# A change to a kernel

A Trainium2 kernel in raw Bass. Each change is traced through the code before it is run; then its result is given, and at the end why.

## The inputs

From the reference program:

~~~python
kernel_name = 'mk_xattn_ffn_d1_seqx_r8_1d4a5e'
~~~

The reference program's inputs, by name, type and shape:

~~~text
x: float32 [4, 256, 128]
ctx_768: float32 [4, 512, 96]
L0_xattn_Wq: float32 [128, 1024]
L0_xattn_Wk: float32 [96, 1024]
L0_xattn_Wv: float32 [96, 1024]
L0_xattn_Wo: float32 [1024, 128]
L0_xattn_bo: float32 [128]
L0_ffn_router_w: float32 [8, 128]
L0_ffn_router_b: float32 [8]
L0_ffn_w1: float32 [8, 128, 512]
L0_ffn_b1: float32 [8, 512]
L0_ffn_w2: float32 [8, 512, 128]
L0_ffn_b2: float32 [8, 128]
L0_ffn_gamma: float32 [128]
L0_ffn_beta: float32 [128]
~~~

## The kernel

This version passes the check below.

~~~python
from contextlib import ExitStack
import concourse.bass as bass
from concourse import mybir
ALU = mybir.AluOpType
ACT = mybir.ActivationFunctionType
F32 = mybir.dt.float32
F32R = mybir.dt.float32r
AX_X = mybir.AxisListType.X
EPS = 1e-5
def xattn_ffn_kernel(nc, x, ctxT, Wq, Wk, Wv, Wo, bo, w1, b1T, w2, b2, gamma, beta, out):
    P = 128
    N, D = x.shape
    C, NKB = ctxT.shape
    INNER = Wq.shape[1]
    DH = 64
    H = INNER // DH
    F = w1.shape[1]
    B = 4
    NQ, NK = N // B, NKB // B
    PAIRS = H // 2
    UNITS = B * PAIRS
    QT, KT, TT = NQ // P, NK // P, NQ // P
    NT = N // P
    FC = F // P
    LN_GROUPS = ((0, 2), (2, 6), (6, 8))
    HALF = INNER // 2
    SCALE = DH ** -0.5
    assert D == P and NK == 512 and QT == 2 and KT == 4 and FC == 4 and PAIRS == 8 and C <= P
    with ExitStack() as ctx:
        def sb(name, shape, dt=F32):
            return ctx.enter_context(nc.sbuf_tensor(name, shape, dt))
        def bank(name):
            return ctx.enter_context(nc.psum_tensor(name, [P, 512], F32))
        def sem(name):
            return ctx.enter_context(nc.semaphore(name))
        x_sb = sb("x_sb", [P, NT, D])
        wq_sb = sb("wq_sb", [D, INNER])
        wk_sb = sb("wk_sb", [C, INNER])
        ctx_sb = sb("ctx_sb", [C, NKB])
        wv_sb = sb("wv_sb", [C, INNER])
        wo_sb = sb("wo_sb", [P, PAIRS, D])
        w1_sb = sb("w1_sb", [D, F])
        w2_sb = sb("w2_sb", [P, FC, D])
        b1_sb = sb("b1_sb", [P, FC])
        rows = sb("rows", [P, 4, D])
        bo_b, b2_b, gamma_b, beta_b = (rows[:, k, :] for k in range(4))
        ctx_hi, ctx_lo = sb("ctx_hi", [C, NKB], F32R), sb("ctx_lo", [C, NKB], F32R)
        wv_hi, wv_lo = sb("wv_hi", [C, INNER], F32R), sb("wv_lo", [C, INNER], F32R)
        wq_hi, wq_lo = sb("wq_hi", [D, INNER], F32R), sb("wq_lo", [D, INNER], F32R)
        wk_hi, wk_lo = sb("wk_hi", [C, INNER], F32R), sb("wk_lo", [C, INNER], F32R)
        xnT_hi, xnT_lo = sb("xnT_hi", [D, N], F32R), sb("xnT_lo", [D, N], F32R)
        q_hh = sb("q_hh", [P, 2, 2, NQ], F32R)
        k_hl = sb("k_hl", [P, 2, 2, NK], F32R)
        q_lo = sb("q_lo", [P, 2, NQ], F32R)
        cv_hi = [sb(f"cv_hi{h}", [C, NK], F32R) for h in range(2)]
        cv_lo = [sb(f"cv_lo{h}", [C, NK], F32R) for h in range(2)]
        ident = sb("ident", [P, P])
        xn = sb("xn", [P, NT, D])
        values = sb("values", [P, KT, INNER])
        probs = sb("probs", [P, 4, NK])
        probsT = sb("probsT", [P, 2, 2, KT, NQ])
        negmax = sb("negmax", [P, 2, 4])
        den = sb("den", [P, 2, 4])
        rden = sb("rden", [P, 2, 4])
        attnT = sb("attnT", [P, 2, NQ])
        neghalf, eps = sb("neghalf", [P, NT]), sb("eps", [P, NT])
        st1, mv1 = sb("st1", [P, NT, 6]), sb("mv1", [P, NT, 2])
        ve1, rs1 = sb("ve1", [P, NT]), sb("rs1", [P, NT])
        st2, mv2 = sb("st2", [P, TT, 6]), sb("mv2", [P, TT, 2])
        ve2, rs2 = sb("ve2", [P, TT]), sb("rs2", [P, TT])
        st3, mv3 = sb("st3", [P, TT, 6]), sb("mv3", [P, TT, 2])
        ve3, rs3 = sb("ve3", [P, TT]), sb("rs3", [P, TT])
        carrier2, carrier3 = sb("carrier2", [P, 1]), sb("carrier3", [P, 1])
        credits = sb("credits", [P, 4])
        xbo = sb("xbo", [P, NT, D])
        x2 = sb("x2", [P, TT, D])
        x2b = sb("x2b", [P, TT, D])
        t_sb = sb("t_sb", [P, TT, D])
        tb2 = sb("tb2", [P, TT, D])
        tT = sb("tT", [D, NQ])
        hid = sb("hid", [P, FC, NQ])
        y_sb = sb("y_sb", [P, TT, D])
        yg = sb("yg", [P, TT, D])
        out_sb = sb("out_sb", [P, NT, D])
        score_bank = [bank(f"score_bank{i}") for i in range(2)]
        ptr_bank = bank("ptr_bank")
        pv_bank = bank("pv_bank")
        q_bank, k_bank = bank("q_bank"), bank("k_bank")
        v_bank = bank("v_bank")
        tail_bank = (*score_bank, q_bank, k_bank)
        wo_bank = bank("wo_bank")
        ld_x0, ld_x1, ld_wq, ld_wk, ld_wv = sem("ld_x0"), sem("ld_x1"), sem("ld_wq"), sem("ld_wk"), sem("ld_wv")
        ld_ctx0, ld_ctx1 = sem("ld_ctx0"), sem("ld_ctx1")
        ld_wo, ld_ffn, ld_rows = sem("ld_wo"), sem("ld_ffn"), sem("ld_rows")
        ld_cv = [sem("ld_cv0"), sem("ld_cv1")]
        consts_made = sem("consts_made")
        ctx_hi_made, ctx_lo_made = sem("ctx_hi_made"), sem("ctx_lo_made")
        ctx_rest = sem("ctx_rest")
        wk_hi_made, wk_lo_made = sem("wk_hi_made"), sem("wk_lo_made")
        wq_hi_made, wq_lo_made = sem("wq_hi_made"), sem("wq_lo_made")
        wv_hi_made, wv_lo_made = sem("wv_hi_made"), sem("wv_lo_made")
        w_rest = sem("w_rest")
        ln1_stats, ln1_aggr, ln1_eps, ln1_rstd = sem("ln1_stats"), sem("ln1_aggr"), sem("ln1_eps"), sem("ln1_rstd")
        xn_made, xT_done, xT_hi_made, xT_lo_made = sem("xn_made"), sem("xT_done"), sem("xT_hi_made"), sem("xT_lo_made")
        xbo_made = sem("xbo_made")
        q_done, q_hi_made, q_lo_made = sem("q_done"), sem("q_hi_made"), sem("q_lo_made")
        q_doubled = [sem("q_doubled0"), sem("q_doubled1")]
        k_done, k_hi_made, k_lo_made = sem("k_done"), sem("k_hi_made"), sem("k_lo_made")
        v_done, v_kept = sem("v_done"), sem("v_kept")
        scored, maxed, exped = sem("scored"), sem("maxed"), sem("exped")
        rden_made, normed, transposed = sem("rden_made"), sem("normed"), sem("transposed")
        ptr_kept = sem("ptr_kept")
        pv_done, attn_kept, wo_done = sem("pv_done"), sem("attn_kept"), sem("wo_done")
        ln2_stats, ln2_aggr, ln2_eps, ln2_rstd = (sem(s) for s in ("ln2_stats", "ln2_aggr", "ln2_eps", "ln2_rstd"))
        t_made, tb2_made = sem("t_made"), sem("tb2_made")
        ffn_done = sem("ffn_done")
        ffn_kept = sem("ffn_kept")
        y_made, ln3_stats, ln3_aggr, ln3_eps, ln3_rstd = (sem(s) for s in ("y_made", "ln3_stats", "ln3_aggr", "ln3_eps", "ln3_rstd"))
        wo_kept = sem("wo_kept")
        x2b_made, yg_made = sem("x2b_made"), sem("yg_made")
        out_made, stored = sem("out_made"), sem("stored")
        tail_hid = sem("tail_hid")
        tail_relu = [sem("tail_relu_act"), sem("tail_relu_dve")]
        def cols(b, n):
            return slice(b * n, b * n + n) if isinstance(b, int) else bass.ds(b * n, n)
        def after(b):
            return nc.s_assert_within(b + 1, 1, B - 1,
                                      skip_runtime_bounds_check_because="used only where b < B - 1")
        def before(b):
            return (b * (B - 1)) // B
        def when(eng, holds, cond, emit):
            if holds:
                emit()
            else:
                with eng.If(cond()):
                    emit()
        block = ctx.enter_context(nc.Block())
        @block.sync
        def _(sp):
            xt = x.rearrange("(t p) d -> p t d", p=P)
            sp.dma_start(x_sb[:, 0:TT, :], xt[:, 0:TT, :]).then_inc(ld_x0, 16)
            sp.dma_start(wk_sb[:, :], Wk).then_inc(ld_wk, 16)
            sp.dma_start(wv_sb[:, :], Wv).then_inc(ld_wv, 16)
            sp.dma_start(x_sb[:, TT:NT, :], xt[:, TT:NT, :]).then_inc(ld_x1, 16)
            def double_queries(u, par):
                sp.wait_ge(q_hi_made, u + 1)
                for h in range(2):
                    src, dst = slice(h * DH, h * DH + DH), slice(DH - h * DH, P - h * DH)
                    sp.dma_start(q_hh[dst, par, h, :].bitcast(F32), q_hh[src, par, h, :].bitcast(F32)).then_inc(q_doubled[par], 16)
            def move_context(half, bb):
                for dst, src in ((cv_hi[half], ctx_hi), (cv_lo[half], ctx_lo)):
                    sp.dma_start(dst[:, :].bitcast(F32), src[:, cols(bb, NK)].bitcast(F32)).then_inc(ld_cv[half], 16)
            double_queries(0, 0)
            double_queries(1, 1)
            for k, row in enumerate((bo, b2, gamma, beta)):
                sp.dma_start(rows[:, k, :], row.partition_broadcast(P)).then_inc(ld_rows, 16)
            sp.wait_ge(ctx_hi_made, 1)
            sp.wait_ge(ctx_lo_made, 1)
            move_context(1, 0)
            sp.dma_start(w1_sb[:, :], w1).then_inc(ld_ffn, 16)
            sp.dma_start(w2_sb[:, :, :], w2.rearrange("(c p) d -> p c d", p=P)).then_inc(ld_ffn, 16)
            sp.dma_start(b1_sb[:, :], b1T).then_inc(ld_ffn, 16)
            def store(fb):
                sp.dma_start(out[cols(fb, NQ), :].rearrange("(t p) d -> p t d", p=P),
                             out_sb[:, cols(fb, TT), :]).then_inc(stored, 16)
            with sp.Fori(0, B) as b:
                for p in range(PAIRS):
                    when(sp, p < PAIRS - 2, lambda: b < B - 1,
                         lambda: double_queries(b * PAIRS + p + 2, p % 2))
                    if p == 2:
                        with sp.If(b < B - 1):
                            sp.wait_ge(ctx_rest, b * 2 + 2)
                            sp.wait_ge(v_done, b * 8 + 4)
                            move_context(0, after(b))
                    if p == 4:
                        with sp.If(b < B - 1):
                            sp.wait_ge(v_done, b * 8 + 8)
                            move_context(1, after(b))
                    if p == 1:
                        with sp.If(b > 1):
                            sp.wait_ge(out_made, before(b) * TT + 1)
                            store(before(before(b)))
            sp.wait_ge(out_made, (B - 1) * TT + 1)
            store(B - 2)
            for t in range((B - 1) * TT, NT):
                sp.wait_ge(out_made, t + 2)
                sp.dma_start(out[t * P:t * P + P, :], out_sb[:, t, :]).then_inc(stored, 16)
            sp.wait_ge(stored, 16 * (B - 1 + TT))
        @block.gpsimd
        def _(pool):
            nc.gpsimd.memset(ident[:, :], 0.0).then_inc(consts_made, 1)
            nc.gpsimd.memset(neghalf[:, :], -0.5).then_inc(consts_made, 1)
            nc.gpsimd.memset(eps[:, :], EPS).then_inc(consts_made, 1)
            pool.wait_ge(consts_made, 3)
            nc.gpsimd.affine_select(out=ident[:, :], in_=ident[:, :], compare_op=ALU.not_equal, fill=1.0,
                                    base=0, pattern=[[-1, P]], channel_multiplier=1).then_inc(consts_made, 1)
            def rstd1(g):
                tiles = slice(*LN_GROUPS[g])
                pool.wait_ge(ln1_aggr, tiles.stop)
                nc.gpsimd.tensor_tensor(ve1[:, tiles], mv1[:, tiles, 1], eps[:, tiles], ALU.add).then_inc(ln1_eps, 1)
                pool.wait_ge(ln1_eps, g + 1)
                nc.gpsimd.tensor_tensor(rs1[:, tiles], ve1[:, tiles], neghalf[:, tiles], ALU.pow).then_inc(ln1_rstd, 1)
            def split(hi, lo, full, s_made, base):
                nc.gpsimd.tensor_copy(hi, full).then_inc(s_made, 1)
                pool.wait_ge(s_made, base + 1)
                nc.gpsimd.tensor_tensor(lo, full, hi.bitcast(F32), ALU.subtract).then_inc(s_made, 1)
            rstd1(0)
            upper = slice(HALF, INNER)
            pool.wait_ge(ld_wv, 16)
            split(wv_hi[:, upper], wv_lo[:, upper], wv_sb[:, upper], w_rest, 0)
            rstd1(1)
            rstd1(2)
            pool.wait_ge(ld_wk, 16)
            split(wk_hi[:, upper], wk_lo[:, upper], wk_sb[:, upper], w_rest, 2)
            pool.wait_ge(ld_wq, 16)
            split(wq_hi[:, upper], wq_lo[:, upper], wq_sb[:, upper], w_rest, 4)
            pool.wait_ge(ld_ctx1, 16)
            for b in range(1, B):
                c = cols(b, NK)
                split(ctx_hi[:, c], ctx_lo[:, c], ctx_sb[:, c], ctx_rest, 2 * b - 2)
            pool.wait_ge(ld_rows, 4 * 16)
            pool.wait_ge(ld_x0, 16)
            pool.wait_ge(ld_x1, 16)
            nc.gpsimd.tensor_tensor(xbo[:, :, :], x_sb[:, :, :],
                                    bo_b.unsqueeze(1).to_broadcast([P, NT, D]), ALU.add).then_inc(xbo_made, 1)
            def per_tile(row):
                return row.unsqueeze(1).to_broadcast([P, TT, D])
            with pool.Fori(0, B) as b:
                pool.wait_ge(ln2_aggr, b * TT + TT)
                nc.gpsimd.tensor_tensor(ve2[:, :], mv2[:, :, 1], eps[:, 0:TT], ALU.add).then_inc(ln2_eps, 1)
                pool.wait_ge(ln2_eps, b + 1)
                nc.gpsimd.tensor_tensor(rs2[:, :], ve2[:, :], neghalf[:, 0:TT], ALU.pow).then_inc(ln2_rstd, 1)
                nc.gpsimd.tensor_tensor(x2b[:, :, :], x2[:, :, :], per_tile(beta_b), ALU.add).then_inc(x2b_made, 1)
                pool.wait_ge(t_made, b * TT + TT)
                nc.gpsimd.tensor_tensor(tb2[:, :, :], t_sb[:, :, :], per_tile(b2_b), ALU.add).then_inc(tb2_made, 1)
                pool.wait_ge(ln3_aggr, b * TT + TT)
                nc.gpsimd.tensor_tensor(ve3[:, :], mv3[:, :, 1], eps[:, 0:TT], ALU.add).then_inc(ln3_eps, 1)
                pool.wait_ge(ln3_eps, b + 1)
                nc.gpsimd.tensor_tensor(rs3[:, :], ve3[:, :], neghalf[:, 0:TT], ALU.pow).then_inc(ln3_rstd, 1)
        @block.scalar
        def _(act):
            act.dma_start(ctx_sb[:, 0:NK], ctxT[:, 0:NK]).then_inc(ld_ctx0, 16)
            act.dma_start(wq_sb[:, :], Wq).then_inc(ld_wq, 16)
            act.dma_start(ctx_sb[:, NK:NKB], ctxT[:, NK:NKB]).then_inc(ld_ctx1, 16)
            act.dma_start(wo_sb[:, :, :], Wo.rearrange("(q p) d -> p q d", p=P)).then_inc(ld_wo, 16)
            def keep_xT_hi(g, src):
                lo, hi = LN_GROUPS[g]
                act.wait_ge(xT_done, g + 1)
                nc.scalar.activation(xnT_hi[:, lo * P:hi * P], src[:, 0:(hi - lo) * P], ACT.Copy).then_inc(xT_hi_made, 1)
            def keep_q_hi(u, par, src=q_bank):
                act.wait_ge(q_done, u + 1)
                for h in range(2):
                    r = slice(h * DH, h * DH + DH)
                    ins = nc.scalar.activation(q_hh[r, par, h, :], src[r, 0:NQ], ACT.Copy, scale=SCALE)
                ins.then_inc(q_hi_made, 1)
            def keep_k_hi(u, par, src=k_bank):
                act.wait_ge(k_done, u + 1)
                for h in range(2):
                    r = slice(h * DH, h * DH + DH)
                    ins = nc.scalar.activation(k_hl[r, par, h, :], src[r, :], ACT.Copy)
                ins.then_inc(k_hi_made, 1)
            def keep_values(n, half, kt, src=v_bank):
                act.wait_ge(v_done, n + 1)
                nc.scalar.activation(values[:, kt, half * HALF:half * HALF + HALF], src[:, :],
                                     ACT.Copy).then_inc(v_kept, 1)
            def exp_tile(n, par, i):
                act.wait_ge(maxed, n + 1)
                nc.scalar.activation(probs[:, i, :], score_bank[i % 2][:, :], ACT.Exp, bias=negmax[:, par, i:i + 1],
                                     accum_out=den[:, par, i:i + 1]).then_inc(exped, 1)
            def keep_transposed(n, par, i):
                h, qt = i // QT, i % QT
                act.wait_ge(transposed, n + 1)
                nc.scalar.activation(probsT[:, par, h, :, qt * P:qt * P + P],
                                     ptr_bank[:, :].rearrange("k (t q) -> k t q", t=KT),
                                     ACT.Copy).then_inc(ptr_kept, 1)
            def keep_tT(fb):
                act.wait_ge(ffn_done, fb * 4 + 1)
                nc.scalar.activation(tT[:, :], v_bank[:, 0:NQ], ACT.Copy).then_inc(ffn_kept, 1)
            def keep_hidden(fb, k):
                act.wait_ge(ffn_done, fb * 4 + 2 + k)
                for j in range(2):
                    c = 2 * k + j
                    ins = nc.scalar.activation(hid[:, c, :], v_bank[:, j * NQ:j * NQ + NQ], ACT.Relu,
                                               bias=b1_sb[:, c:c + 1])
                ins.then_inc(ffn_kept, 1)
            def high_half(hi, full, s_loaded, s_made):
                act.wait_ge(s_loaded, 16)
                nc.scalar.activation(hi, full, ACT.Copy).then_inc(s_made, 1)
            high_half(ctx_hi[:, 0:NK], ctx_sb[:, 0:NK], ld_ctx0, ctx_hi_made)
            high_half(wk_hi[:, 0:HALF], wk_sb[:, 0:HALF], ld_wk, wk_hi_made)
            high_half(wq_hi[:, 0:HALF], wq_sb[:, 0:HALF], ld_wq, wq_hi_made)
            high_half(wv_hi[:, 0:HALF], wv_sb[:, 0:HALF], ld_wv, wv_hi_made)
            keep_k_hi(0, 0, k_bank)
            keep_xT_hi(0, ptr_bank)
            keep_q_hi(0, 0)
            keep_k_hi(1, 1, score_bank[1])
            keep_q_hi(1, 1, wo_bank)
            exp_tile(0, 0, 0)
            keep_values(0, 0, 0)
            keep_values(1, 0, 1, pv_bank)
            exp_tile(1, 0, 1)
            keep_xT_hi(1, pv_bank)
            exp_tile(2, 0, 2)
            keep_values(2, 0, 2, ptr_bank)
            exp_tile(3, 0, 3)
            keep_xT_hi(2, wo_bank)
            keep_values(3, 0, 3)
            act.wait_ge(ld_ffn, 3 * 16)
            with act.Fori(0, B) as b:
                for p in range(PAIRS):
                    par, nxt = p % 2, (p + 1) % 2
                    n = b * (4 * PAIRS) + 4 * p
                    for i in range(4):
                        keep_transposed(n + i, par, i)
                        when(act, p < PAIRS - 1, lambda: b < B - 1, lambda: exp_tile(n + 4 + i, nxt, i))
                        if i == 0:
                            when(act, p < PAIRS - 2, lambda: b < B - 1,
                                 lambda: keep_q_hi(b * PAIRS + p + 2, par))
                        if i == 1:
                            when(act, p < PAIRS - 2, lambda: b < B - 1,
                                 lambda: keep_k_hi(b * PAIRS + p + 2, par))
                            if p == 3:
                                when(act, False, lambda: b > 0, lambda: keep_tT(before(b)))
                            if p in (4, 5):
                                when(act, False, lambda: b > 0, lambda: keep_hidden(before(b), p - 4))
                    when(act, p < 4, lambda: b < B - 1,
                         lambda: keep_values(b * 8 + 4 + p, 1 if p < 4 else 0, p % 4))
            keep_tT(B - 1)
            for c in range(0, FC, 2):
                act.wait_ge(tail_hid, c + 1)
                nc.scalar.activation(hid[:, c, :], tail_bank[c][:, 0:NQ], ACT.Relu,
                                     bias=b1_sb[:, c:c + 1]).then_inc(tail_relu[0], 1)
        @block.vector
        def _(dve):
            def stats(st, mv, src, tiles, s_stats, s_aggr, base, carrier=None):
                for k, t in enumerate(tiles):
                    nc.vector.bn_stats(st[:, t, :], src[:, t, :]).then_inc(s_stats, 1)
                for k, t in enumerate(tiles):
                    if isinstance(base, int):
                        dve.wait_ge(s_stats, base + k + 1)
                    elif k == 0:
                        dve.wait_ge(s_stats, base + len(tiles))
                        nc.vector.memset(carrier[:, :], 0.0)
                    nc.vector.bn_aggr(mv[:, t, :], st[:, t, :]).then_inc(s_aggr, 1)
            def apply_norm(dst, src, mv, rs, t, s_made):
                nc.vector.tensor_scalar(dst[:, t, :], src[:, t, :], mv[:, t, 0:1], rs[:, t:t + 1],
                                        ALU.subtract, ALU.mult).then_inc(s_made, 1)
            def low_half(lo, full, hi, s_made):
                nc.vector.tensor_tensor(lo, full, hi.bitcast(F32), ALU.subtract).then_inc(s_made, 1)
            def keep_xT_lo(g, src):
                lo, hi = LN_GROUPS[g]
                dve.wait_ge(xT_hi_made, g + 1)
                low_half(xnT_lo[:, lo * P:hi * P], src[:, 0:(hi - lo) * P], xnT_hi[:, lo * P:hi * P], xT_lo_made)
            def keep_q_lo(u, par, src=q_bank):
                dve.wait_ge(q_hi_made, u + 1)
                for h in range(2):
                    r = slice(h * DH, h * DH + DH)
                    ins = nc.vector.scalar_tensor_tensor(out=q_lo[r, par, :], in0=src[r, 0:NQ], scalar=SCALE,
                                                         in1=q_hh[r, par, h, :].bitcast(F32),
                                                         op0=ALU.mult, op1=ALU.subtract)
                ins.then_inc(q_lo_made, 1)
            def keep_k_lo(u, par, src=k_bank):
                dve.wait_ge(k_hi_made, u + 1)
                for h in range(2):
                    r, across = slice(h * DH, h * DH + DH), slice(DH - h * DH, P - h * DH)
                    ins = nc.vector.tensor_tensor(k_hl[across, par, h, :], src[r, :],
                                                  k_hl[r, par, h, :].bitcast(F32), ALU.subtract)
                ins.then_inc(k_lo_made, 1)
            def row_max(n, par, i):
                dve.wait_ge(scored, n + 1)
                nc.vector.tensor_reduce(negmax[:, par, i:i + 1], score_bank[i % 2][:, :], AX_X, ALU.max,
                                        negate=True).then_inc(maxed, 1)
            def row_rden(n, par, i):
                dve.wait_ge(exped, n + 1)
                nc.vector.reciprocal(rden[:, par, i:i + 1], den[:, par, i:i + 1]).then_inc(rden_made, 1)
            def row_norm(n, par, i):
                dve.wait_ge(rden_made, n + 1)
                nc.vector.tensor_scalar(probs[:, i, :], probs[:, i, :], rden[:, par, i:i + 1], None,
                                        ALU.mult).then_inc(normed, 1)
            def keep_attn(u, par):
                dve.wait_ge(pv_done, u + 1)
                nc.vector.tensor_copy(attnT[:, par, :], pv_bank[:, 0:NQ]).then_inc(attn_kept, 1)
            def residual(fb):
                dve.wait_ge(wo_done, fb * PAIRS + PAIRS)
                dve.wait_ge(xbo_made, 1)
                dve.wait_ge(out_made, fb * TT + 1)
                xr = xbo[:, 2 * fb:2 * fb + TT, :] if isinstance(fb, int) else xbo[:, bass.ds(fb * TT, TT), :]
                nc.vector.tensor_tensor(x2[:, :, :], wo_bank[:, 0:NQ].rearrange("p (t d) -> p t d", t=TT), xr,
                                        ALU.add).then_inc(wo_kept, 1)
                dve.wait_ge(wo_kept, fb + 2)
                stats(st2, mv2, x2, range(TT), ln2_stats, ln2_aggr, fb * TT, carrier2)
            def norm2(fb):
                dve.wait_ge(ln2_rstd, fb + 1)
                for t in range(TT):
                    apply_norm(t_sb, x2, mv2, rs2, t, t_made)
            def finish_y(fb, done):
                dve.wait_ge(ffn_done, done)
                dve.wait_ge(tb2_made, fb + 1)
                nc.vector.tensor_tensor(y_sb[:, :, :], v_bank[:, 0:NQ].rearrange("p (t d) -> p t d", t=TT),
                                        tb2[:, :, :], ALU.add).then_inc(ffn_kept, 1)
            def y_stats(fb, kept):
                dve.wait_ge(ffn_kept, kept)
                stats(st3, mv3, y_sb, range(TT), ln3_stats, ln3_aggr, fb * TT, carrier3)
            def last_sum(fb):
                dve.wait_ge(ln3_rstd, fb + 1)
                for t in range(TT):
                    nc.vector.scalar_tensor_tensor(out=yg[:, t, :], in0=y_sb[:, t, :], scalar=mv3[:, t, 0:1],
                                                   in1=gamma_b, op0=ALU.subtract, op1=ALU.mult).then_inc(yg_made, 1)
                dve.wait_ge(x2b_made, fb + 1)
                for t in range(TT):
                    dve.wait_ge(yg_made, fb * TT + t + 1)
                    o = out_sb[:, fb * TT + t, :] if isinstance(fb, int) else \
                        out_sb[:, bass.ds(fb * TT + t, 1), :].rearrange("p t d -> p (t d)")
                    nc.vector.scalar_tensor_tensor(out=o, in0=yg[:, t, :], scalar=rs3[:, t:t + 1],
                                                   in1=x2b[:, t, :], op0=ALU.mult, op1=ALU.add).then_inc(out_made, 1)
            nc.vector.memset(credits[:, 0:1], 0.0).then_inc(ffn_kept, 4)
            nc.vector.memset(credits[:, 1:2], 0.0).then_inc(wo_kept, 1)
            nc.vector.memset(credits[:, 2:3], 0.0).then_inc(out_made, 1)
            nc.vector.memset(credits[:, 3:4], 0.0).then_inc(ptr_kept, 1)
            def stats1(g):
                stats(st1, mv1, x_sb, range(*LN_GROUPS[g]), ln1_stats, ln1_aggr, LN_GROUPS[g][0])
            def norm1(g):
                dve.wait_ge(ln1_rstd, g + 1)
                for t in range(*LN_GROUPS[g]):
                    apply_norm(xn, x_sb, mv1, rs1, t, xn_made)
            dve.wait_ge(ld_x0, 16)
            stats1(0)
            dve.wait_ge(ctx_hi_made, 1)
            low_half(ctx_lo[:, 0:NK], ctx_sb[:, 0:NK], ctx_hi[:, 0:NK], ctx_lo_made)
            dve.wait_ge(wk_hi_made, 1)
            low_half(wk_lo[:, 0:HALF], wk_sb[:, 0:HALF], wk_hi[:, 0:HALF], wk_lo_made)
            norm1(0)
            dve.wait_ge(wq_hi_made, 1)
            low_half(wq_lo[:, 0:HALF], wq_sb[:, 0:HALF], wq_hi[:, 0:HALF], wq_lo_made)
            keep_k_lo(0, 0, k_bank)
            keep_xT_lo(0, ptr_bank)
            dve.wait_ge(wv_hi_made, 1)
            low_half(wv_lo[:, 0:HALF], wv_sb[:, 0:HALF], wv_hi[:, 0:HALF], wv_lo_made)
            keep_q_lo(0, 0)
            keep_k_lo(1, 1, score_bank[1])
            dve.wait_ge(ld_x1, 16)
            stats1(1)
            keep_q_lo(1, 1, wo_bank)
            row_max(0, 0, 0)
            norm1(1)
            row_rden(0, 0, 0)
            row_max(1, 0, 1)
            row_norm(0, 0, 0)
            stats1(2)
            row_rden(1, 0, 1)
            row_max(2, 0, 2)
            row_norm(1, 0, 1)
            keep_xT_lo(1, pv_bank)
            norm1(2)
            row_rden(2, 0, 2)
            row_max(3, 0, 3)
            row_norm(2, 0, 2)
            keep_xT_lo(2, wo_bank)
            with dve.Fori(0, B) as b:
                for p in range(PAIRS):
                    par, nxt = p % 2, (p + 1) % 2
                    n = b * (4 * PAIRS) + 4 * p
                    for i in range(4):
                        if i == 0:
                            row_rden(n + 3, par, 3)
                        if i == 3:
                            when(dve, p > 0, lambda: b > 0, lambda: keep_attn(b * PAIRS + p - 1, nxt))
                        def sums_and_max():
                            if i:
                                row_rden(n + 4 + i - 1, nxt, i - 1)
                            row_max(n + 4 + i, nxt, i)
                        when(dve, p < PAIRS - 1, lambda: b < B - 1, sums_and_max)
                        if i == 1:
                            when(dve, p < PAIRS - 2, lambda: b < B - 1,
                                 lambda: keep_q_lo(b * PAIRS + p + 2, par))
                        if i == 2:
                            when(dve, p < PAIRS - 2, lambda: b < B - 1,
                                 lambda: keep_k_lo(b * PAIRS + p + 2, par))
                        if i == 0:
                            row_norm(n + 3, par, 3)
                        else:
                            when(dve, p < PAIRS - 1, lambda: b < B - 1,
                                 lambda: row_norm(n + 4 + i - 1, nxt, i - 1))
                        if i == 2 and p == 1:
                            when(dve, False, lambda: b > 0, lambda: residual(before(b)))
                        if i == 0 and p == 2:
                            when(dve, False, lambda: b > 0, lambda: norm2(before(b)))
                        if i == 2 and p == 6:
                            when(dve, False, lambda: b > 0, lambda: finish_y(before(b), before(b) * 4 + 4))
                        if i == 3 and p == 6:
                            when(dve, False, lambda: b > 0, lambda: y_stats(before(b), before(b) * 4 + 8))
                        if i == 1 and p == 7:
                            when(dve, False, lambda: b > 0, lambda: last_sum(before(b)))
            keep_attn(UNITS - 1, 1)
            residual(B - 1)
            norm2(B - 1)
            for c in range(1, FC, 2):
                dve.wait_ge(tail_hid, c + 1)
                nc.vector.tensor_scalar(hid[:, c, :], tail_bank[c][:, 0:NQ], b1_sb[:, c:c + 1], 0.0,
                                        ALU.add, ALU.max).then_inc(tail_relu[1], 1)
            finish_y(B - 1, (B - 1) * 4 + 2)
            y_stats(B - 1, B * 4 + 2)
            last_sum(B - 1)
        @block.tensor
        def _(pe):
            def three(dst, w, m, start=True):
                (w_hi, w_lo), (m_hi, m_lo) = w, m
                nc.tensor.matmul(dst, w_hi, m_hi, start=start, stop=False)
                nc.tensor.matmul(dst, w_hi, m_lo, start=False, stop=False)
                return nc.tensor.matmul(dst, w_lo, m_hi, start=False, stop=True)
            def transpose_x(g, dst):
                lo, hi = LN_GROUPS[g]
                pe.wait_ge(xn_made, hi)
                for t in range(lo, hi):
                    ins = nc.tensor.transpose(dst[:, (t - lo) * P:(t - lo) * P + P], xn[:, t, :], ident[:, :])
                ins.then_inc(xT_done, 1)
            def project_q(p, bb, dst=q_bank):
                c = slice(p * P, p * P + P)
                three(dst[:, 0:NQ], (wq_hi[:, c], wq_lo[:, c]),
                      (xnT_hi[:, cols(bb, NQ)], xnT_lo[:, cols(bb, NQ)])).then_inc(q_done, 1)
            def project_k(p, bb, dst=k_bank):
                c = slice(p * P, p * P + P)
                three(dst[:, :], (wk_hi[:, c], wk_lo[:, c]),
                      (ctx_hi[:, cols(bb, NK)], ctx_lo[:, cols(bb, NK)])).then_inc(k_done, 1)
            def value_piece(chi, clo, half, kt, dst=v_bank):
                k, c = slice(kt * P, kt * P + P), slice(half * HALF, half * HALF + HALF)
                three(dst[:, :], (chi[:, k], clo[:, k]), (wv_hi[:, c], wv_lo[:, c])).then_inc(v_done, 1)
            def score(par, i):
                h, qt = i // QT, i % QT
                q, r = slice(qt * P, qt * P + P), slice(h * DH, h * DH + DH)
                nc.tensor.matmul(score_bank[i % 2][:, :], q_hh[:, par, h, q], k_hl[:, par, h, :], start=True, stop=False)
                nc.tensor.matmul(score_bank[i % 2][:, :], q_lo[r, par, q], k_hl[r, par, h, :],
                                 start=False, stop=True).then_inc(scored, 1)
            def transpose_probs(i):
                for kt in range(KT):
                    ins = nc.tensor.transpose(ptr_bank[:, kt * P:kt * P + P], probs[:, i, kt * P:kt * P + P],
                                              ident[:, :])
                ins.then_inc(transposed, 1)
            def times_values(p, par, key_tiles):
                for kt in key_tiles:
                    for h in range(2):
                        c = (2 * p + h) * DH
                        ins = nc.tensor.matmul(pv_bank[h * DH:h * DH + DH, 0:NQ], values[:, kt, c:c + DH],
                                               probsT[:, par, h, kt, :], start=(kt == 0), stop=(kt == KT - 1))
                if kt == KT - 1:
                    ins.then_inc(pv_done, 1)
            def out_project(p, par):
                for t in range(TT):
                    ins = nc.tensor.matmul(wo_bank[:, t * D:t * D + D], attnT[:, par, t * P:t * P + P],
                                           wo_sb[:, p, :], start=(p == 0 and t == 0), stop=(p == PAIRS - 1),
                                           skip_group_check=True)
                ins.then_inc(wo_done, 1)
            def ffn_piece(k, fb):
                if k == 0:
                    pe.wait_ge(t_made, fb * TT + TT)
                    for t in range(TT):
                        ins = nc.tensor.transpose(v_bank[:, t * P:t * P + P], t_sb[:, t, :], ident[:, :])
                elif k < 3:
                    pe.wait_ge(ffn_kept, fb * 4 + 4 + k)
                    for j in range(2):
                        c = 2 * (k - 1) + j
                        ins = nc.tensor.matmul(v_bank[:, j * NQ:j * NQ + NQ], w1_sb[:, c * P:c * P + P], tT[:, :],
                                               start=True, stop=True)
                else:
                    pe.wait_ge(ffn_kept, fb * 4 + 4 + 3)
                    for t in range(TT):
                        for c in range(FC):
                            ins = nc.tensor.matmul(v_bank[:, t * D:t * D + D], hid[:, c, t * P:t * P + P],
                                                   w2_sb[:, c, :], start=(c == 0), stop=(c == FC - 1))
                ins.then_inc(ffn_done, 1)
            pe.wait_ge(ctx_lo_made, 1)
            pe.wait_ge(wk_lo_made, 1)
            project_k(0, 0)
            project_k(1, 0, score_bank[1])
            pe.wait_ge(consts_made, 4)
            transpose_x(0, ptr_bank)
            pe.wait_ge(wq_lo_made, 1)
            pe.wait_ge(xT_lo_made, 1)
            project_q(0, 0)
            project_q(1, 0, wo_bank)
            pe.wait_ge(wv_lo_made, 1)
            value_piece(ctx_hi, ctx_lo, 0, 0)
            value_piece(ctx_hi, ctx_lo, 0, 1, pv_bank)
            pe.wait_ge(q_lo_made, 1)
            pe.wait_ge(k_lo_made, 1)
            pe.wait_ge(q_doubled[0], 32)
            score(0, 0)
            value_piece(ctx_hi, ctx_lo, 0, 2, ptr_bank)
            pe.wait_ge(k_lo_made, 2)
            score(0, 1)
            pe.wait_ge(v_kept, 1)
            value_piece(ctx_hi, ctx_lo, 0, 3)
            pe.wait_ge(v_kept, 2)
            transpose_x(1, pv_bank)
            pe.wait_ge(exped, 1)
            score(0, 2)
            pe.wait_ge(exped, 2)
            score(0, 3)
            pe.wait_ge(q_lo_made, 2)
            transpose_x(2, wo_bank)
            pe.wait_ge(xT_lo_made, 3)
            pe.wait_ge(ld_wo, 16)
            pe.wait_ge(ld_ffn, 3 * 16)
            pe.wait_ge(v_kept, 3)
            with pe.Fori(0, B) as b:
                for p in range(PAIRS):
                    par, nxt = p % 2, (p + 1) % 2
                    u = b * PAIRS + p
                    n = b * (4 * PAIRS) + 4 * p
                    for i in range(4):
                        def next_score():
                            pe.wait_ge(exped, n + i + 3)
                            if i == 0:
                                pe.wait_ge(q_lo_made, u + 2)
                                pe.wait_ge(k_lo_made, u + 2)
                                pe.wait_ge(q_doubled[nxt], b * (32 * PAIRS // 2) + 32 * ((p + 1) // 2 + 1))
                            score(nxt, i)
                        when(pe, p < PAIRS - 1, lambda: b < B - 1, next_score)
                        pe.wait_ge(normed, n + i + 1)
                        pe.wait_ge(ptr_kept, n + i + 1)
                        transpose_probs(i)
                        if i == 0:
                            def next_queries():
                                if p == 2:
                                    pe.wait_ge(w_rest, 6)
                                project_q((p + 2) % PAIRS, b if p < PAIRS - 2 else after(b))
                            when(pe, p < PAIRS - 2, lambda: b < B - 1, next_queries)
                            def out_project_before():
                                pe.wait_ge(attn_kept, before(b) * PAIRS + PAIRS - 1 if p == 0 else u - 1)
                                if p == 2:
                                    pe.wait_ge(wo_kept, b + 1)
                                out_project((p - 2) % PAIRS, par)
                            when(pe, p > 1, lambda: b > 0, out_project_before)
                            def prev_values():
                                if p in (1, 5):
                                    pe.wait_ge(v_kept, b * 8 + 4 + p - 1)
                                times_values((p - 1) % PAIRS, nxt, range(0, KT // 2))
                            when(pe, p > 0, lambda: b > 0, prev_values)
                        if i == 1:
                            def next_keys():
                                if p == 6:
                                    pe.wait_ge(ctx_rest, b * 2 + 2)
                                project_k((p + 2) % PAIRS, b if p < PAIRS - 2 else after(b))
                            when(pe, p < PAIRS - 2, lambda: b < B - 1, next_keys)
                            def next_ffn_piece():
                                when(pe, p < 5, lambda: b < B - 1, lambda: pe.wait_ge(v_kept, b * 8 + 4 + p))
                                ffn_piece(p - 3, before(b))
                            if 3 <= p <= 6:
                                when(pe, False, lambda: b > 0, next_ffn_piece)
                        if i == 2:
                            when(pe, p > 0, lambda: b > 0,
                                 lambda: times_values((p - 1) % PAIRS, nxt, range(KT // 2, KT)))
                        if i == 3:
                            def next_value_piece():
                                pe.wait_ge(v_kept, b * 8 + 4 + p)
                                if 3 <= p <= 6:
                                    pe.wait_ge(ffn_kept, b * 4 + p - 2)
                                if p == 0:
                                    pe.wait_ge(w_rest, 2)
                                half = 1 if p < 4 else 0
                                pe.wait_ge(ld_cv[half], (b + 1) * 32)
                                value_piece(cv_hi[half], cv_lo[half], half, p % 4)
                            when(pe, p < 4, lambda: b < B - 1, next_value_piece)
            pe.wait_ge(ptr_kept, UNITS * 4 + 1)
            pe.wait_ge(attn_kept, UNITS - 1)
            out_project(PAIRS - 2, 0)
            times_values(PAIRS - 1, 1, range(KT))
            pe.wait_ge(attn_kept, UNITS)
            out_project(PAIRS - 1, 1)
            ffn_piece(0, B - 1)
            pe.wait_ge(ffn_kept, B * 4 + 1)
            for c in range(FC):
                nc.tensor.matmul(tail_bank[c][:, 0:NQ], w1_sb[:, c * P:c * P + P], tT[:, :],
                                 start=True, stop=True).then_inc(tail_hid, 1)
            for c in range(FC):
                pe.wait_ge(tail_relu[c % 2], c // 2 + 1)
                for t in range(TT):
                    ins = nc.tensor.matmul(v_bank[:, t * D:t * D + D], hid[:, c, t * P:t * P + P], w2_sb[:, c, :],
                                           start=(c == 0 and t == 0), stop=(c == FC - 1), skip_group_check=True)
            ins.then_inc(ffn_done, 1)
def kernel(x, ctx_768, L0_xattn_Wq, L0_xattn_Wk, L0_xattn_Wv, L0_xattn_Wo, L0_xattn_bo,
           L0_ffn_router_w, L0_ffn_router_b, L0_ffn_w1, L0_ffn_b1, L0_ffn_w2, L0_ffn_b2,
           L0_ffn_gamma, L0_ffn_beta):
    import numpy as np
    import concourse.bacc as bacc
    from concourse.bass_utils import run_bass_kernel_spmd
    B, NQ, D = x.shape
    C = ctx_768.shape[2]
    P = 128
    arrays = {
        "x": np.asarray(x).reshape(B * NQ, D),
        "ctxT": np.asarray(ctx_768).transpose(2, 0, 1).reshape(C, -1),
        "Wq": np.asarray(L0_xattn_Wq),
        "Wk": np.asarray(L0_xattn_Wk),
        "Wv": np.asarray(L0_xattn_Wv),
        "Wo": np.asarray(L0_xattn_Wo),
        "bo": np.asarray(L0_xattn_bo),
        "w1": np.asarray(L0_ffn_w1)[0],
        "b1T": np.asarray(L0_ffn_b1)[0].reshape(-1, P).T,
        "w2": np.asarray(L0_ffn_w2)[0],
        "b2": np.asarray(L0_ffn_b2)[0],
        "gamma": np.asarray(L0_ffn_gamma),
        "beta": np.asarray(L0_ffn_beta),
    }
    arrays = {f"in_{k}": np.ascontiguousarray(v) for k, v in arrays.items()}
    nc = bacc.Bacc("TRN2", target_bir_lowering=False, num_devices=1)
    args = [nc.dram_tensor(k, v.shape, mybir.dt.from_np(v.dtype), kind="ExternalInput").ap()
            for k, v in arrays.items()]
    args.append(nc.dram_tensor("out", (B * NQ, D), F32, kind="ExternalOutput").ap())
    xattn_ffn_kernel(nc, *args)
    r = run_bass_kernel_spmd(nc, [arrays], core_ids=[0])
    return r.results[0]["out"].reshape(B, NQ, D)
~~~

## The check

Each version is built for the chip and then run in the instruction-level simulator with its race detector on. The run must end, and the outputs must be finite and agree with the reference within bounds. A version can fail by a data race, a semaphore race, a deadlock, NaN or inf, wrong values, a read of memory that it has not written, or a refusal by the build. The simulator fills memory that was never written with NaN and refuses most reads of bytes that still belong to an earlier tile. The race detector takes semaphore waits and drains, with what follows from them, as order. Queue order serves between TensorE's matmuls and transposes, except in the row-tile case below; on another engine it does not order a compute instruction's write after an earlier compute instruction's read, whatever the distance. It also counts as data races, when nothing orders them, two engines on one PSUM bank and 32-partition quadrant, reads included; two matmuls from different row tiles of one tiling mode into one bank and quadrant; and two Pool instructions in which different Q7 cores both read or both write the same 16 partitions, the cores being counted from each operand's start partition. A wait on an engine's compute instruction covers its earlier compute instructions. Most reads of SBUF or PSUM bytes last written under another tensor's name are refused, padding included.

## Change 1, to the kernel above

~~~diff
--- before.py
+++ after.py
@@ -22,7 +22,8 @@
     QT, KT, TT = NQ // P, NK // P, NQ // P
     NT = N // P
     FC = F // P
-    LN_GROUPS = ((0, 2), (2, 6), (6, 8))
+    LN_GROUPS = ((0, 2), (2, 8))
+    XT_GROUPS = ((0, 2), (2, 6), (6, 8))
     HALF = INNER // 2
     SCALE = DH ** -0.5
     assert D == P and NK == 512 and QT == 2 and KT == 4 and FC == 4 and PAIRS == 8 and C <= P
@@ -142,6 +143,7 @@
             sp.dma_start(wk_sb[:, :], Wk).then_inc(ld_wk, 16)
             sp.dma_start(wv_sb[:, :], Wv).then_inc(ld_wv, 16)
             sp.dma_start(x_sb[:, TT:NT, :], xt[:, TT:NT, :]).then_inc(ld_x1, 16)
+            sp.dma_start(ctx_sb[:, NK:NKB], ctxT[:, NK:NKB]).then_inc(ld_ctx1, 16)
             def double_queries(u, par):
                 sp.wait_ge(q_hi_made, u + 1)
                 for h in range(2):
@@ -150,13 +152,13 @@
             def move_context(half, bb):
                 for dst, src in ((cv_hi[half], ctx_hi), (cv_lo[half], ctx_lo)):
                     sp.dma_start(dst[:, :].bitcast(F32), src[:, cols(bb, NK)].bitcast(F32)).then_inc(ld_cv[half], 16)
-            double_queries(0, 0)
-            double_queries(1, 1)
-            for k, row in enumerate((bo, b2, gamma, beta)):
-                sp.dma_start(rows[:, k, :], row.partition_broadcast(P)).then_inc(ld_rows, 16)
             sp.wait_ge(ctx_hi_made, 1)
             sp.wait_ge(ctx_lo_made, 1)
             move_context(1, 0)
+            double_queries(1, 1)
+            sp.dma_start(wo_sb[:, :, :], Wo.rearrange("(q p) d -> p q d", p=P)).then_inc(ld_wo, 16)
+            for k, row in enumerate((bo, b2, gamma, beta)):
+                sp.dma_start(rows[:, k, :], row.partition_broadcast(P)).then_inc(ld_rows, 16)
             sp.dma_start(w1_sb[:, :], w1).then_inc(ld_ffn, 16)
             sp.dma_start(w2_sb[:, :, :], w2.rearrange("(c p) d -> p c d", p=P)).then_inc(ld_ffn, 16)
             sp.dma_start(b1_sb[:, :], b1T).then_inc(ld_ffn, 16)
@@ -205,11 +207,10 @@
                 pool.wait_ge(s_made, base + 1)
                 nc.gpsimd.tensor_tensor(lo, full, hi.bitcast(F32), ALU.subtract).then_inc(s_made, 1)
             rstd1(0)
+            rstd1(1)
             upper = slice(HALF, INNER)
             pool.wait_ge(ld_wv, 16)
             split(wv_hi[:, upper], wv_lo[:, upper], wv_sb[:, upper], w_rest, 0)
-            rstd1(1)
-            rstd1(2)
             pool.wait_ge(ld_wk, 16)
             split(wk_hi[:, upper], wk_lo[:, upper], wk_sb[:, upper], w_rest, 2)
             pool.wait_ge(ld_wq, 16)
@@ -241,10 +242,8 @@
         def _(act):
             act.dma_start(ctx_sb[:, 0:NK], ctxT[:, 0:NK]).then_inc(ld_ctx0, 16)
             act.dma_start(wq_sb[:, :], Wq).then_inc(ld_wq, 16)
-            act.dma_start(ctx_sb[:, NK:NKB], ctxT[:, NK:NKB]).then_inc(ld_ctx1, 16)
-            act.dma_start(wo_sb[:, :, :], Wo.rearrange("(q p) d -> p q d", p=P)).then_inc(ld_wo, 16)
             def keep_xT_hi(g, src):
-                lo, hi = LN_GROUPS[g]
+                lo, hi = XT_GROUPS[g]
                 act.wait_ge(xT_done, g + 1)
                 nc.scalar.activation(xnT_hi[:, lo * P:hi * P], src[:, 0:(hi - lo) * P], ACT.Copy).then_inc(xT_hi_made, 1)
             def keep_q_hi(u, par, src=q_bank):
@@ -277,6 +276,7 @@
                 act.wait_ge(ffn_done, fb * 4 + 1)
                 nc.scalar.activation(tT[:, :], v_bank[:, 0:NQ], ACT.Copy).then_inc(ffn_kept, 1)
             def keep_hidden(fb, k):
+                act.wait_ge(ld_ffn, 3 * 16)
                 act.wait_ge(ffn_done, fb * 4 + 2 + k)
                 for j in range(2):
                     c = 2 * k + j
@@ -290,22 +290,26 @@
             high_half(wk_hi[:, 0:HALF], wk_sb[:, 0:HALF], ld_wk, wk_hi_made)
             high_half(wq_hi[:, 0:HALF], wq_sb[:, 0:HALF], ld_wq, wq_hi_made)
             high_half(wv_hi[:, 0:HALF], wv_sb[:, 0:HALF], ld_wv, wv_hi_made)
-            keep_k_hi(0, 0, k_bank)
+            keep_k_hi(0, 0)
             keep_xT_hi(0, ptr_bank)
             keep_q_hi(0, 0)
+            act.wait_ge(q_hi_made, 1)
+            for h in range(2):
+                r, across = slice(h * DH, h * DH + DH), slice(DH - h * DH, P - h * DH)
+                ins = nc.scalar.activation(q_hh[across, 0, h, :], q_hh[r, 0, h, :].bitcast(F32), ACT.Copy)
+            ins.then_inc(q_doubled[0], 32)
             keep_k_hi(1, 1, score_bank[1])
             keep_q_hi(1, 1, wo_bank)
             exp_tile(0, 0, 0)
             keep_values(0, 0, 0)
+            exp_tile(1, 0, 1)
             keep_values(1, 0, 1, pv_bank)
-            exp_tile(1, 0, 1)
-            keep_xT_hi(1, pv_bank)
             exp_tile(2, 0, 2)
             keep_values(2, 0, 2, ptr_bank)
             exp_tile(3, 0, 3)
+            keep_values(3, 0, 3)
+            keep_xT_hi(1, pv_bank)
             keep_xT_hi(2, wo_bank)
-            keep_values(3, 0, 3)
-            act.wait_ge(ld_ffn, 3 * 16)
             with act.Fori(0, B) as b:
                 for p in range(PAIRS):
                     par, nxt = p % 2, (p + 1) % 2
@@ -348,7 +352,7 @@
             def low_half(lo, full, hi, s_made):
                 nc.vector.tensor_tensor(lo, full, hi.bitcast(F32), ALU.subtract).then_inc(s_made, 1)
             def keep_xT_lo(g, src):
-                lo, hi = LN_GROUPS[g]
+                lo, hi = XT_GROUPS[g]
                 dve.wait_ge(xT_hi_made, g + 1)
                 low_half(xnT_lo[:, lo * P:hi * P], src[:, 0:(hi - lo) * P], xnT_hi[:, lo * P:hi * P], xT_lo_made)
             def keep_q_lo(u, par, src=q_bank):
@@ -432,29 +436,27 @@
             norm1(0)
             dve.wait_ge(wq_hi_made, 1)
             low_half(wq_lo[:, 0:HALF], wq_sb[:, 0:HALF], wq_hi[:, 0:HALF], wq_lo_made)
-            keep_k_lo(0, 0, k_bank)
             keep_xT_lo(0, ptr_bank)
+            keep_k_lo(0, 0)
             dve.wait_ge(wv_hi_made, 1)
             low_half(wv_lo[:, 0:HALF], wv_sb[:, 0:HALF], wv_hi[:, 0:HALF], wv_lo_made)
             keep_q_lo(0, 0)
             keep_k_lo(1, 1, score_bank[1])
+            keep_q_lo(1, 1, wo_bank)
+            row_max(0, 0, 0)
             dve.wait_ge(ld_x1, 16)
             stats1(1)
-            keep_q_lo(1, 1, wo_bank)
-            row_max(0, 0, 0)
-            norm1(1)
             row_rden(0, 0, 0)
             row_max(1, 0, 1)
             row_norm(0, 0, 0)
-            stats1(2)
             row_rden(1, 0, 1)
             row_max(2, 0, 2)
             row_norm(1, 0, 1)
-            keep_xT_lo(1, pv_bank)
-            norm1(2)
+            norm1(1)
             row_rden(2, 0, 2)
             row_max(3, 0, 3)
             row_norm(2, 0, 2)
+            keep_xT_lo(1, pv_bank)
             keep_xT_lo(2, wo_bank)
             with dve.Fori(0, B) as b:
                 for p in range(PAIRS):
@@ -509,7 +511,7 @@
                 nc.tensor.matmul(dst, w_hi, m_lo, start=False, stop=False)
                 return nc.tensor.matmul(dst, w_lo, m_hi, start=False, stop=True)
             def transpose_x(g, dst):
-                lo, hi = LN_GROUPS[g]
+                lo, hi = XT_GROUPS[g]
                 pe.wait_ge(xn_made, hi)
                 for t in range(lo, hi):
                     ins = nc.tensor.transpose(dst[:, (t - lo) * P:(t - lo) * P + P], xn[:, t, :], ident[:, :])
@@ -571,36 +573,32 @@
             pe.wait_ge(ctx_lo_made, 1)
             pe.wait_ge(wk_lo_made, 1)
             project_k(0, 0)
-            project_k(1, 0, score_bank[1])
             pe.wait_ge(consts_made, 4)
             transpose_x(0, ptr_bank)
+            project_k(1, 0, score_bank[1])
             pe.wait_ge(wq_lo_made, 1)
             pe.wait_ge(xT_lo_made, 1)
             project_q(0, 0)
             project_q(1, 0, wo_bank)
             pe.wait_ge(wv_lo_made, 1)
             value_piece(ctx_hi, ctx_lo, 0, 0)
-            value_piece(ctx_hi, ctx_lo, 0, 1, pv_bank)
             pe.wait_ge(q_lo_made, 1)
             pe.wait_ge(k_lo_made, 1)
             pe.wait_ge(q_doubled[0], 32)
             score(0, 0)
-            value_piece(ctx_hi, ctx_lo, 0, 2, ptr_bank)
+            value_piece(ctx_hi, ctx_lo, 0, 1, pv_bank)
             pe.wait_ge(k_lo_made, 2)
             score(0, 1)
-            pe.wait_ge(v_kept, 1)
-            value_piece(ctx_hi, ctx_lo, 0, 3)
-            pe.wait_ge(v_kept, 2)
-            transpose_x(1, pv_bank)
+            value_piece(ctx_hi, ctx_lo, 0, 2, ptr_bank)
             pe.wait_ge(exped, 1)
             score(0, 2)
             pe.wait_ge(exped, 2)
             score(0, 3)
+            pe.wait_ge(v_kept, 2)
+            value_piece(ctx_hi, ctx_lo, 0, 3)
+            transpose_x(1, pv_bank)
             pe.wait_ge(q_lo_made, 2)
             transpose_x(2, wo_bank)
-            pe.wait_ge(xT_lo_made, 3)
-            pe.wait_ge(ld_wo, 16)
-            pe.wait_ge(ld_ffn, 3 * 16)
             pe.wait_ge(v_kept, 3)
             with pe.Fori(0, B) as b:
                 for p in range(PAIRS):
@@ -632,6 +630,10 @@
                                 out_project((p - 2) % PAIRS, par)
                             when(pe, p > 1, lambda: b > 0, out_project_before)
                             def prev_values():
+                                if p == 1:
+                                    pe.wait_ge(xT_lo_made, len(XT_GROUPS))
+                                    pe.wait_ge(ld_wo, 16)
+                                    pe.wait_ge(ld_ffn, 3 * 16)
                                 if p in (1, 5):
                                     pe.wait_ge(v_kept, b * 8 + 4 + p - 1)
                                 times_values((p - 1) % PAIRS, nxt, range(0, KT // 2))
~~~

### Trace

1. Hunks in order.
- `LN_GROUPS` becomes ((0,2),(2,8)); `XT_GROUPS` keeps the three old groups.
- SP: takes the `ld_ctx1` load; drops `double_queries(0, 0)`; order becomes `move_context(1, 0)`, `double_queries(1, 1)`, `ld_wo` load, rows, ffn loads.
- Pool: `rstd1(1)` follows `rstd1(0)`; `rstd1(2)` goes.
- ACT: loses two DMAs; `keep_xT_hi` uses `XT_GROUPS`; `keep_hidden` waits on `ld_ffn`; two Copy activations within `q_hh` raise `q_doubled[0]` by 32; keeps reordered; the prologue `ld_ffn` wait goes.
- DVE: `keep_xT_lo` uses `XT_GROUPS`; prologue reordered; `stats1(2)`, `norm1(2)` go.
- PE: prologue reordered over `score_bank[1]`, `pv_bank`, `ptr_bank`, `v_bank`, `wo_bank`; waits on `xT_lo_made`, `ld_wo`, `ld_ffn` move into `prev_values` at p == 1.

2. Layer-norm counts. `stats1(0)` brings `ln1_aggr` to 2, `stats1(1)` with base 2 to 8. `rstd1(1)` waits for `tiles.stop` = 8 and covers tiles 2..7 of `ve1`, `rs1` (width NT = 8). `norm1(1)` waits `ln1_rstd` 2 and brings `xn_made` to 8. `transpose_x` waits 2, 6, 8. All reachable.

3. Deadlock through Pool? Pool now blocks until `stats1(1)`, which follows `row_max(0, 0, 0)`. That needs `score(0, 0)`, whose waits (`q_lo_made` 1, `k_lo_made` 1, `q_doubled[0]` 32) need no `w_rest`. PE first awaits `w_rest` in the loop at p = 0, i = 3. No cycle.

4. The new ACT copy. For h = 0 it reads `q_hh[0:64, 0, 0, :]` and writes partitions 64:128; h = 1 is the mirror. The bytes read were written by `keep_q_hi(0, 0)`, and `act.wait_ge(q_hi_made, 1)` orders that. Read and written regions are disjoint. DVE's `keep_q_lo(0, 0)` reads only the `r` halves in SBUF. PE reads the doubled halves after `q_doubled[0]` 32. An output at another start partition appears on DVE in `keep_k_lo`; for ACT the Trainium skill does not say whether it is refused. Both starts are 0 or 64 with 64 partitions, SBUF to SBUF.

5. `q_doubled[0]` is raised by 32 by an engine, later by DMAs. The Trainium skill, page "DMA: Bandwidth & Descriptors", states that a DMA semaphore is dedicated and must be 0 at first DMA use. Here it stands at 32 when SP issues `double_queries(2, 0)`. The waits remain multiples of 16: 32 in the prologue, 64 at b = 0, p = 1 (`32 * ((p + 1) // 2 + 1)`), 160 at p = 7. Can different increments meet the wait for 32? The DMAs of unit 2 follow `q_hi_made` 3, from `keep_q_hi(2)`, after `q_done` 3, issued by PE after it passed that wait. The increments are ordered. Whether the builder accepts the mix is not shown in the printed lines; the same holds for an increment of 32 on a compute instruction, where `then_inc(ffn_kept, 4)` shows only that values above 1 build. The old `double_queries(1, 1)` already served `q_doubled[1]`, first awaited at 32 for p = 0.

6. PE prologue, bank by bank.
- `ptr_bank`: `transpose_x(0)`, read by ACT then DVE; `value_piece(.., 2, ptr_bank)` follows `xT_lo_made` 1. ACT keeps it as `v_done` 3; `pe.wait_ge(v_kept, 3)` precedes the loop's `transpose_probs(0)`.
- `score_bank[1]`: `project_k(1)`, then `score(0, 1)` after `k_lo_made` 2, which follows `k_hi_made` 2.
- `pv_bank`: first written by piece 1; `transpose_x(1, pv_bank)` follows `v_kept` 2, the second keep being `keep_values(1, 0, 1, pv_bank)`.
- `v_bank`: piece 0, then piece 3 after `v_kept` 2, which covers keep 0.
- `wo_bank`: `project_q(1)`, then `transpose_x(2)` after `q_lo_made` 2.
`v_done` order is v_bank, pv_bank, ptr_bank, v_bank, matching the keeps n = 0..3. Each overwrite has its wait.

7. Does the prologue complete? ACT `exp_tile(1)` needs `row_max(1)`, behind `stats1(1)` and `row_rden(0)`; both are free. `keep_values(3)` needs piece 3, behind `score(0, 3)` (`exped` 2). `keep_xT_hi(1)` needs `transpose_x(1)`, needing `xn_made` 6 from `norm1(1)`, which on DVE follows `row_norm(1)`, needing `exped` 2 only. DVE then does `row_rden(2)`, `row_max(3)`, `row_norm(2)`, `keep_xT_lo(1)`, `keep_xT_lo(2)`. `xT_done` 3 follows `xn_made` 8. No wait points backwards.

8. ACT and DVE on one score bank. `row_max(2)` on bank 0 needs `scored` 3, issued after `exped` 1. `exp_tile(n)` follows `maxed` n+1. Loop score at i = 0 waits `exped` 3, at i = 1 `exped` 4. These pairs stay ordered.

9. The moved waits. At b = 0, p = 0, `prev_values` and `out_project_before` are skipped by `b > 0`, and the p = 0 work uses `q_bank`, `k_bank`, `ptr_bank`, `v_bank`, score banks. `project_q(2, b=0)` reads `xnT` columns 0:256, group 0. The first write of `pv_bank` is `times_values` at p = 1, directly after `xT_lo_made` 3, which covers ACT's and DVE's reads of `pv_bank` and `wo_bank`. `out_project` first runs at p = 2, after `ld_wo`. At p = 0 with b > 0 the trip b = 0 has already passed these waits. `after(b)` columns are first read at p = 6. `values` tile 3 is covered by `v_kept` 4 at p = 1; `next_value_piece` at p = 0 waits `v_kept` 4 before overwriting `v_bank`.

10. `ld_ffn` on ACT. `keep_hidden` first runs at b = 1, p = 4, with the new wait, before the tail Relu. DVE's tail read of `b1_sb` follows `tail_hid`, from PE, which passed `ld_ffn` 48. SP issues the ffn loads after `q_hi_made` 2 only, which needs nothing from the loop.

11. WAR on the ACT-written halves. `double_queries(2, 0)` overwrites them after `q_hi_made` 3, later on ACT than the copy. PE's reads in `score(0, 3)` precede `project_q(2)` and so `q_done` 3. The copy's own reads versus `keep_q_hi(2)` writes on ACT: copy, `q_doubled[0]`, PE, `q_done` 3, ACT wait; a semaphore chain, not queue order.

12. SP. `ld_ctx1` and `ld_wo` each still have one DMA of 16. `move_context(1, 0)` keeps both waits. `probs[:, 0]` is rewritten by `exp_tile(4)` after `keep_transposed(0)` waits `transposed` 1; its `score(nxt, 0)` follows `q_doubled[1]` 32.

13. Weighing. No race, cycle or unwritten read follows from the printed lines. The riskiest new access is the cross-partition ACT copy into `q_hh`, closed by `act.wait_ge(q_hi_made, 1)` before it and `pe.wait_ge(q_doubled[0], 32)` after it. The open risk is a refusal of the mixed semaphore or of the partition shift, which no printed line establishes. The version is expected to pass.

Verdict before the run: it passes the check (chance of passing: 72 in 100).

### Result

The version passed the check.

## Why change 1 passed

A near version failed with a data race:

~~~text
PsumBankConflict: PSUM bank conflict (core 0): DVE READ(q_bank) and the earlier Activation READ(q_bank) both use PSUM bank 4, partitions 0-31, and nothing orders them: the earlier instruction is Activation instruction #12 and engine DVE is only synchronized with Activation instructions through #11.
Prior Instruction I-296 : ACT Activation out=[dt.float32r@q_hh_set+65536:[[1024, 64], [1, 256]]] in=[dt.float32@q_bank_set:[[512, 64], [1, 256]], 0, 0.125, 0] func=ActivationFunctionType.Copy 
[cut]
~~~

From that version to this one:

~~~diff
--- before.py
+++ after.py
@@ -294,7 +294,8 @@
             keep_xT_hi(0, ptr_bank)
             keep_q_hi(0, 0)
+            act.wait_ge(q_hi_made, 1)
             for h in range(2):
                 r, across = slice(h * DH, h * DH + DH), slice(DH - h * DH, P - h * DH)
-                ins = nc.scalar.activation(q_hh[across, 0, h, :], q_bank[r, 0:NQ], ACT.Copy, scale=SCALE)
+                ins = nc.scalar.activation(q_hh[across, 0, h, :], q_hh[r, 0, h, :].bitcast(F32), ACT.Copy)
             ins.then_inc(q_doubled[0], 32)
             keep_k_hi(1, 1, score_bank[1])
~~~

The easiest place to break was the new ACT doubling of unit 0's queries. DVE's `keep_q_lo(0, 0)` reads `q_bank` after only `dve.wait_ge(q_hi_made, u + 1)`. That is safe while `q_hi_made` rides on ACT's last read of `q_bank`, as in the kernel before the change. This version keeps it so: the copies read `q_hh[r, 0, h, :].bitcast(F32)` in SBUF, and `act.wait_ge(q_hi_made, 1)` orders that read after ACT's own writes.

The near version read `q_bank[r, 0:NQ]` again after the increment. The message names that copy: output `q_hh_set+65536` is 64 rows of 1024 elements, so partitions 64:128, h = 0, with input `q_bank_set` and scale 0.125. It is Activation instruction #12, and DVE is synchronized only through #11, likely the end of `keep_q_hi(0, 0)`. The DVE reader is likely `keep_q_lo(0, 0)`.

The rule comes from the message: two engines on one PSUM bank and quadrant need an order, reads included. The Trainium skill, page "PSUM — Partial Sum Buffer", agrees: a ScalarE read overlapping a VectorE read there raises `PSUM_COLLISION` and can return wrong data. The partition-shifted ACT copy and the mixed `q_doubled[0]` on a chip: not run.

The trace in hindsight. The forecast was right. Step 4 decided it, with the SBUF source and `act.wait_ge(q_hi_made, 1)`, but it never checked ACT against DVE on `q_bank`, where the near version failed, and step 6 omitted that bank.

Step 7, "needing `exped` 2 only": `row_max(2, 0, 2)` ahead needs `scored` 3, and `norm1(1)` waits `ln1_rstd` 2. Step 10, "after `q_hi_made` 2 only": SP also waits `ctx_hi_made` 1 and `ctx_lo_made` 1. Neither forms a cycle.

Steps 4 and 5 left builder behaviour open. The result settles that build and simulator accept the partition shift on ACT, the engine increment of 32, and the semaphore shared with DMAs; it settles nothing about the chip.

To carry over. When ACT instructions are added after a PSUM evacuation, check whether they read the same bank after the increment that releases DVE to it. If their source is SBUF that ACT just wrote, check for a semaphore wait on that write.
